# A change to a kernel

A Trainium2 kernel in raw Bass. Each change is traced through the code before it is run; then its result is given, and at the end why.

## The inputs

From the reference program:

~~~python
kernel_name = 'mk_decoder_postln_d1_seqx_r8_e6f4ec'
~~~

The reference program's inputs, by name, type and shape:

~~~text
x: float32 [8, 100, 512]
ctx_4096: float32 [8, 1444, 512]
L0_attn_Lambda_ri: float32 [64, 2]
L0_attn_p_ri: float32 [64, 2]
L0_attn_q_ri: float32 [64, 2]
L0_attn_Vc_ri: float32 [64, 64, 2]
L0_attn_Ct_ri: float32 [1, 64, 2]
L0_attn_Bp: float32 [64, 1]
L0_attn_D: float32 [1]
L0_attn_log_step: float32 [1]
L0_xattn_Wq: float32 [512, 4096]
L0_xattn_Wk: float32 [512, 512]
L0_xattn_Wv: float32 [512, 512]
L0_xattn_Wo: float32 [4096, 512]
L0_ffn_w1: float32 [1376, 512]
L0_ffn_w3: float32 [1376, 512]
L0_ffn_w2: float32 [512, 1376]
L0_ffn_lora_A1: float32 [16, 512]
L0_ffn_lora_B1: float32 [1376, 16]
L0_ffn_lora_A3: float32 [16, 512]
L0_ffn_lora_B3: float32 [1376, 16]
L0_ffn_lora_A2: float32 [16, 1376]
L0_ffn_lora_B2: float32 [512, 16]
~~~

## The kernel

This version passes the check below. Parts that the changes do not touch are left out, as marked.

~~~python
import math
from contextlib import ExitStack
import numpy as np
import concourse.bass as bass
from concourse import mybir
FP32 = mybir.dt.float32
FP16 = mybir.dt.float16
BF16 = mybir.dt.bfloat16
ALU = mybir.AluOpType
ACT = mybir.ActivationFunctionType
AX = mybir.AxisListType
B, TOK, DM = 8, 100, 512
NTOK = B * TOK
CTX = 1444
KEYS = CTX + TOK
NH, NKV, HD = 32, 4, 128
G = NH // NKV
HID, RANK = 1376, 16
NST = 64
KC = DM // 128
EPS = 1e-5
LORA = 2.0
NCH = -(-KEYS // 128)
LASTK = KEYS - 128 * (NCH - 1)
NCT = -(-CTX // 128)
KT_N = KEYS // 4
GQ = G * TOK
HALF = GQ // 2
TH = NTOK // 2
SX = 32.0
SW = 512.0
SQ = 32.0
SP_LOG2 = 13
SO = 256.0
SG = 64.0
SR = 1024.0
def ch_rows(c):
    return 128 if c < NCH - 1 else LASTK
# ... lines 39 to 56 left out
def s4_and_queries(nc, dram):
    with ExitStack() as ctx:
        sb = lambda n, s, d=FP32: ctx.enter_context(nc.sbuf_tensor(n, s, d))
        sem = lambda n: ctx.enter_context(nc.semaphore(n))
# ... lines 61 to 89 left out
        ring = ctx.enter_context(nc.psum_tensor("a_ring", [128, 2, 2, 512], FP32))
        pmisc = ctx.enter_context(nc.psum_tensor("a_misc", [128, 4, 512], FP32))
# ... lines 92 to 169 left out
        def _(dve):
            link = split_chain(dve, s["dve_chain"])
            V = nc.vector
# ... lines 173 to 265 left out
        def _(act):
            A = nc.scalar
# ... lines 268 to 294 left out
        def _(pe):
            T = nc.tensor
# ... lines 297 to 353 left out
PARTS = ((0, 0), (0, 1), (1, 0))
# ... lines 355 to 365 left out
def pair_plan(last):
    plan, n = [], 0
    for bb in range(2):
        for tasks in batch_tasks(not (last and bb == 1)):
            plan.append([(t, n + i) for i, t in enumerate(tasks)])
            n += len(tasks)
    return plan, n
PLAN, NTASK = pair_plan(False)
PLAN_LAST, _ = pair_plan(True)
def number_of(plan, what):
    return next(n for step in plan for t, n in step if t == what[0] and what[1] <= n < what[2])
def attention(nc, dram):
    with ExitStack() as ctx:
        sb = lambda n, s, d=FP32: ctx.enter_context(nc.sbuf_tensor(n, s, d))
        sem = lambda n: ctx.enter_context(nc.semaphore(n))
        ident, identh = sb("b_ident", [128, 128]), sb("b_identh", [128, 128], BF16)
        ones = sb("ones", [128, 1])
# ... lines 383 to 386 left out
        kt = sb("kt", [128, 2, 2, KEYS], FP16)
        v16 = sb("v16", [128, 2, 2, NCH, 512], FP16)
        q16 = sb("q16", [128, 2, 2, GQ], FP16)
        sc = sb("sc", [128, NCH, GQ])
        p32 = sb("p32", [128, 4, GQ])
        rm, acc, o32 = sb("rm", [128, GQ]), sb("acc", [128, GQ]), sb("o32", [128, GQ])
        ost = sb("ost", [128, 2, 2, GQ], FP16)
        m32, r32 = sb("m32", [TOK, G]), sb("r32", [TOK, G])
        mh, ml = sb("mh", [TOK, G], BF16), sb("ml", [TOK, G], BF16)
        rh, rl = sb("rh", [TOK, G], FP16), sb("rl", [TOK, G], FP16)
        pair = ctx.enter_context(nc.psum_tensor("pair", [128, 2, 2, 512], FP32))
        pv = ctx.enter_context(nc.psum_tensor("pv", [128, 2, 512], FP32))
        misc = ctx.enter_context(nc.psum_tensor("misc", [128, 2, 512], FP32))
        w32 = sc[:, :, :].rearrange("p c n -> p (c n)")[:, 0:2 * KC * 512].rearrange("p (w c n) -> p w c n", w=2, c=KC)
        pp = sc[:, :, :].bitcast(FP16)
        names = ("const_in", "wk_in", "wv_in", "w_hi", "w_lo", "const_set", "s_mm", "s_copied", "rm_done", "sum_mm", "small",
                 "r_done", "rb_mm", "on_done", "o_copied", "o_hi", "o_lo", "max_mm", "m_done", "mb_mm", "sub_done",
                 "exp_done", "p_hi", "p_lo", "acc_done", "pv_mm", "task_mm", "task_hi", "task_lo",
                 "lat_in0", "lat_in1", "q_in0", "q_in1", "out0", "out1", "cn0", "cn1", "cn2")
        s = {n: sem("b_" + n) for n in names}
        lat_in, q_in, outs = ((s[n + "0"], s[n + "1"]) for n in ("lat_in", "q_in", "out"))
        cn_in = (s["cn0"], s["cn1"], s["cn2"])
        def p_part(part, c, r0, r1, c0, c1):
            return pp[r0:r1, c, GQ * part + c0:GQ * part + c1]
        def two(ap):
            return ap.rearrange("p (a n) -> p a n", a=2)
        def task_bank(task, n):
            kind, nxt, h, i = task
            bank = misc[:, (NTASK0 + n) % 2, :]
            if kind == "K":
                return bank[:, 0:KT_N]
            if kind == "V":
                return bank[0:ch_rows(i), :]
            r = min(128, CTX - 128 * i)
            return bank.rearrange("p (c n) -> p c n", c=KC)[:, :, 0:r]
        def task_dst(task, bpar, hpar, part):
            kind, nxt, h, i = task
            if kind == "K":
                return kt[:, hpar, part, KT_N * i:KT_N * (i + 1)]
            if kind == "V":
                return v16[0:ch_rows(i), bpar, part, i, :]
            r = min(128, CTX - 128 * i)
            return ctxt[:, bpar, part, :, 128 * i:128 * i + r]
        def task_scale(task):
            return SX if task[0] == "T" else SQ / (SX * SW)
# ... lines 432 to 435 left out
        def _(sp):
            ctx_rows = dram["ctx"]
            def load_tile(b, t):
                r = min(128, CTX - 128 * t)
                src = ctx_rows[bass.ds(b, 1), 128 * t:128 * t + r, :].rearrange("o p d -> (o p) d")
                sp.dma_start(cnat[0:r, t % 3, :], src).then_inc(cn_in[t % 3], 16)
            def load_rows(b, par):
                for part in range(2):
                    sp.dma_start(ctxt[:, par, part, :, CTX:KEYS],
                                 dram["x1t_d"][part, :, :, bass.ds(b * TOK, TOK)]).then_inc(lat_in[par], 16)
            def load_q(gs, par):
                for part in range(2):
                    sp.dma_start(q16[:, par, part, :],
                                 dram["q_d"][part, bass.ds(gs, 1), :, :].rearrange("o p n -> (o p) n")).then_inc(q_in[par], 16)
            def tile_number(plan, bb, t):
                return next(n for step in plan[4 * bb:4 * bb + 4] for task, n in step if task[0] == "T" and task[3] == t)
            for par in range(2):
                sp.dma_start(ident[64 * par:64 * (par + 1), :], dram["ident"][64 * par:64 * (par + 1), :]).then_inc(outs[par], 16)
            sp.dma_start(w32[:, 0], dram["wk"].rearrange("(c p) n -> p c n", c=KC)).then_inc(s["wk_in"], 16)
            for t in range(3):
                load_tile(0, t)
            sp.dma_start(w32[:, 1], dram["wv"].rearrange("(c p) n -> p c n", c=KC)).then_inc(s["wv_in"], 16)
            load_rows(0, 0)
            load_q(0, 0)
            load_q(1, 1)
            for t in range(3, NCT):
                sp.wait_ge(s["task_mm"], t - 2)
                load_tile(0, t)
            sp.wait_ge(s["task_mm"], NCT)
            for t in range(3):
                load_tile(1, t)
            def body(it, plan, last):
                for st in range(8):
                    bb, h, gs = st // 4, st % 4, 8 * it + st
                    b = 2 * it + bb
                    has_next = not (last and bb == 1)
                    base = NTASK0 + NTASK * it
                    if h == 0 and has_next:
                        sp.wait_ge(s["task_mm"], base + plan[st][0][1])
                        load_rows(b + 1, (bb + 1) % 2)
                    if h in (0, 1) and has_next:
                        for t in (range(3, 9) if h == 0 else range(9, NCT)):
                            sp.wait_ge(s["task_mm"], base + tile_number(plan, bb, t - 3) + 1)
                            load_tile(b + 1, t)
                    if h == 3 and not last:
                        sp.wait_ge(s["task_mm"], base + tile_number(plan, bb, NCT - 1) + 1)
                        for t in range(3):
                            load_tile(b + 2, t)
                    if not (last and st >= 6):
                        sp.wait_ge(s["s_mm"], NCH * (gs + 1))
                        load_q(gs + 2, st % 2)
                    sp.wait_ge(s["o_lo"], gs + 1)
                    for part in range(2):
                        sp.dma_start(dram["o_d"][part, h, bass.ds(b, 1), :, :].rearrange("o p n -> (o p) n"),
                                     ost[:, st % 2, part, :]).then_inc(outs[st % 2], 16)
            with sp.Fori(0, B // 2 - 1) as it:
                body(it, PLAN, False)
            body(B // 2 - 1, PLAN_LAST, True)
            for par in range(2):
                sp.wait_ge(outs[par], 16 + 32 * (NKV * B // 2))
        @block.tensor
        def _(pe):
            T = nc.tensor
            def do_task(task, n, idx, bpar, hpar, waits=()):
                kind, nxt, h, i = task
                if waits:
                    for sm, v in waits:
                        pe.wait_ge(sm, v)
                if not isinstance(idx, int) or idx >= 2:
                    pe.wait_ge(s["task_lo"], idx - 1)
                out = task_bank(task, n)
                if kind == "T":
                    for c in range(KC):
                        mm = T.transpose(misc[:, (NTASK0 + n) % 2, 128 * c:128 * (c + 1)], cnat[:, i % 3, 128 * c:128 * (c + 1)], ident[:])
                else:
                    k = 0
                    for wp, xp in PARTS:
                        for c in range(KC):
                            if kind == "K":
                                lhs, rhs = wk16[:, wp, c, HD * h:HD * (h + 1)], ctxt[:, bpar, xp, c, KT_N * i:KT_N * (i + 1)]
                            else:
                                lhs, rhs = ctxt[:, bpar, xp, c, 128 * i:128 * i + ch_rows(i)], wv16[:, wp, c, :]
                            mm = T.matmul(out, lhs, rhs, start=(k == 0), stop=(k == 11))
                            k += 1
                mm.then_inc(s["task_mm"], 1)
            def scores_chunks(gs, par):
                for c in range(NCH):
                    if c == 0 and not (isinstance(gs, int) and gs == 0):
                        pe.wait_ge(s["sub_done"], NCH * gs)
                    if c >= 2:
                        pe.wait_ge(s["s_copied"], NCH * gs + c - 1)
                    r = ch_rows(c)
                    for kp, qp in PARTS:
                        for hf in range(2):
                            mm = T.matmul(pair[0:r, c % 2, hf, 0:HALF], kt[:, par, kp, 128 * c:128 * c + r],
                                          q16[:, par, qp, HALF * hf:HALF * (hf + 1)], start=(kp == 0 and qp == 0), stop=(kp == 1))
                    mm.then_inc(s["s_mm"], 1)
            def broadcast(cols, to):
                for g in range(G):
                    for part in range(2):
                        mm = T.matmul(pair[:, to, g // 4, TOK * (g % 4):TOK * (g % 4 + 1)],
                                      cols[part][:, g:g + 1].to_broadcast([TOK, 128]), identh[0:TOK, 0:TOK],
                                      start=(part == 0), stop=(part == 1))
                return mm
            for par in range(2):
                pe.wait_ge(outs[par], 16)
            for n, task in enumerate(prologue_tasks):
                kind, i = task[0], task[3]
# ... lines 544 to 546 left out
                elif kind == "V":
                    waits.append((s["task_lo"], i + 1 if i < NCT else NCT))
                    if i == 0:
                        waits.append((s["w_lo"], 2))
                    if i == NCT - 1:
                        waits.append((lat_in[0], 32))
                do_task(task, n - NTASK0, n, 0, 0, waits)
            pe.wait_ge(s["const_set"], 3)
            pe.wait_ge(q_in[0], 32)
            pe.wait_ge(s["task_lo"], NTASK0)
            scores_chunks(0, 0)
            do_task(PLAN[0][0][0], 0, NTASK0, 0, 1)
            def body(it, plan, last):
                base = NTASK0 + NTASK * it
                for st in range(8):
                    bb, h, gs = st // 4, st % 4, 8 * it + st
                    final = last and st == 7
                    def side(k, tasks, nst):
                        task, n = tasks[k]
                        nbb, kind, i = nst // 4, task[0], task[3]
                        bpar = (nbb + task[1]) % 2
                        waits = []
                        nb = 2 * it + nbb + 1
                        if kind == "T":
                            waits.append((cn_in[i % 3], 64 * nb + 16 * (i // 3 + 1)))
                        if kind == "V":
                            t = min(i, NCT - 1)
                            tn = next(m for step in plan[4 * nbb:4 * nbb + 4] for tk, m in step if tk[0] == "T" and tk[3] == t)
                            waits.append((s["task_lo"], base + tn + 1))
                        if kind == "K" and task[1] == 1 and i == 0:
                            tn = next(m for step in plan[4 * nbb:4 * nbb + 4] for tk, m in step if tk[0] == "T" and tk[3] == NCT - 1)
                            waits.append((s["task_lo"], base + tn + 1))
                            waits.append((lat_in[bpar], 32 * it + 32 * ((nbb + 1) // 2 + 1)))
                        do_task(task, n, base + n, bpar, (nst + 1) % 2, waits)
                    tasks = plan[st]
                    pe.wait_ge(s["rm_done"], (NCH - 1) * (gs + 1))
                    pe.wait_ge(s["s_copied"], NCH * (gs + 1))
                    for g in range(G):
                        mm = T.transpose(pair[0:TOK, 1, g // 4, 128 * (g % 4):128 * (g % 4 + 1)], rm[:, TOK * g:TOK * (g + 1)], ident[:])
                    mm.then_inc(s["max_mm"], 1)
                    if len(tasks) > 1:
                        side(1, tasks, st)
                    pe.wait_ge(s["m_done"], gs + 1)
                    broadcast((mh, ml), 0).then_inc(s["mb_mm"], 1)
                    for k in range(2, len(tasks)):
                        side(k, tasks, st)
                    if h == 0:
                        pe.wait_ge(s["task_lo"], base + plan[st][0][1])
                    for c in range(NCH):
                        pe.wait_ge(s["p_lo"], NCH * gs + c + 1)
                        r = ch_rows(c)
                        for vp, pt in PARTS:
                            for hf in range(2):
                                mm = T.matmul(pv[:, hf, 0:HALF], v16[0:r, bb, vp, c, HD * h:HD * (h + 1)],
                                              p_part(pt, c, 0, r, HALF * hf, HALF * (hf + 1)),
                                              start=(c == 0 and vp == 0 and pt == 0), stop=(c == NCH - 1 and vp == 1))
                    mm.then_inc(s["pv_mm"], 1)
                    nst = st + 1
                    if not final:
                        pe.wait_ge(q_in[nst % 2], 32 * (4 * it + nst // 2 + 1))
                        keys_end = max(n for (t, n) in tasks if t[0] == "K") + 1
                        pe.wait_ge(s["task_lo"], base + keys_end)
                        scores_chunks(gs + 1, nst % 2)
                        pe.wait_ge(s["s_copied"], NCH * (gs + 1) + NCH - 1)
                    else:
                        pe.wait_ge(s["sub_done"], NCH * (gs + 1))
                    pe.wait_ge(s["acc_done"], (NCH - 1) * (gs + 1))
                    for g in range(G):
                        mm = T.matmul(pair[0:TOK, 1, 0, HALF + g:HALF + g + 1], acc[:, TOK * g:TOK * (g + 1)], ones[:], start=True, stop=True)
                    mm.then_inc(s["sum_mm"], 1)
                    if not final:
                        if nst < 8:
                            if plan[nst]:
                                side(0, plan[nst], nst)
                        else:
                            do_task(PLAN[0][0][0], NTASK, base + NTASK, 0, 1)
                        pe.wait_ge(s["s_copied"], NCH * (gs + 2))
                    pe.wait_ge(s["r_done"], gs + 1)
                    broadcast((rh, rl), 0).then_inc(s["rb_mm"], 1)
            with pe.Fori(0, B // 2 - 1) as it:
                body(it, PLAN, False)
            body(B // 2 - 1, PLAN_LAST, True)
        @block.scalar
        def _(act):
            A = nc.scalar
            def hi(task, n, idx, bpar, hpar):
                act.wait_ge(s["task_mm"], idx + 1)
                A.mul(task_dst(task, bpar, hpar, 0), task_bank(task, n), task_scale(task)).then_inc(s["task_hi"], 1)
            def copies(gs):
                for c in range(NCH):
                    act.wait_ge(s["s_mm"], NCH * gs + c + 1)
                    r = ch_rows(c)
                    A.copy(two(sc[0:r, c, :]), pair[0:r, c % 2, :, 0:HALF]).then_inc(s["s_copied"], 1)
            for w in range(2):
                act.wait_ge(s[("wk_in", "wv_in")[w]], 16)
                A.mul((wk16, wv16)[w][:, 0], w32[:, w], SW).then_inc(s["w_hi"], 1)
            for n, task in enumerate(prologue_tasks):
                hi(task, n - NTASK0, n, 0, 0)
            copies(0)
            hi(PLAN[0][0][0], 0, NTASK0, 0, 1)
            act.wait_ge(s["const_set"], 3)
            def body(it, plan, last):
                base = NTASK0 + NTASK * it
                for st in range(8):
                    gs = 8 * it + st
                    final = last and st == 7
                    def side(k, tasks, nst):
                        task, n = tasks[k]
                        hi(task, n, base + n, (nst // 4 + task[1]) % 2, (nst + 1) % 2)
                    tasks = plan[st]
                    if len(tasks) > 1:
                        side(1, tasks, st)
                    def p_high(c):
                        r = ch_rows(c)
                        act.wait_ge(s["exp_done"], NCH * gs + c + 1)
                        A.copy(p_part(0, c, 0, r, 0, GQ), p32[0:r, c % 4, :]).then_inc(s["p_hi"], 1)
                    for c in range(NCH):
                        r = ch_rows(c)
                        act.wait_ge(s["sub_done"], NCH * gs + c + 1)
                        if c >= 4:
                            act.wait_ge(s["p_lo"], NCH * gs + c - 3)
                            act.wait_ge(s["acc_done"], (NCH - 1) * gs + max(1, c - 4))
                        A.activation(p32[0:r, c % 4, :], sc[0:r, c, :], ACT.Exp, bias=ebias[0:r, :],
                                     scale=1.0 / (SQ * SQ * math.sqrt(HD))).then_inc(s["exp_done"], 1)
                        if c >= 1:
                            p_high(c - 1)
                        if 2 <= c + 1 < len(tasks):
                            side(c + 1, tasks, st)
                    p_high(NCH - 1)
                    for k in range(NCH + 1, len(tasks)):
                        side(k, tasks, st)
                    act.wait_ge(s["pv_mm"], gs + 1)
                    A.mul(two(o32[:]), pv[:, :, 0:HALF], SO / (2.0 ** SP_LOG2 * SQ * SR)).then_inc(s["o_copied"], 1)
                    nst = st + 1
                    if not final:
                        copies(gs + 1)
                        if nst < 8:
                            if plan[nst]:
                                side(0, plan[nst], nst)
                        else:
                            hi(PLAN[0][0][0], NTASK, base + NTASK, 0, 1)
                    act.wait_ge(s["on_done"], gs + 1)
                    act.wait_ge(outs[st % 2], 16 + 32 * (4 * it + st // 2))
                    A.copy(ost[:, st % 2, 0, :], o32[:]).then_inc(s["o_hi"], 1)
            with act.Fori(0, B // 2 - 1) as it:
                body(it, PLAN, False)
            body(B // 2 - 1, PLAN_LAST, True)
        @block.vector
        def _(dve):
            V = nc.vector
            def lo(task, n, idx, bpar, hpar):
                dve.wait_ge(s["task_hi"], idx + 1)
                V.scalar_tensor_tensor(task_dst(task, bpar, hpar, 1), task_bank(task, n), task_scale(task),
                                       task_dst(task, bpar, hpar, 0), ALU.mult, ALU.subtract).then_inc(s["task_lo"], 1)
            def running_max(gs):
                for c in range(1, NCH):
                    r = ch_rows(c)
                    dve.wait_ge(s["s_copied"], NCH * gs + c + 1)
                    if c >= 2:
                        dve.wait_ge(s["rm_done"], (NCH - 1) * gs + c - 1)
                    V.tensor_tensor(rm[0:r, :], sc[0:r, 0, :] if c == 1 else rm[0:r, :], sc[0:r, c, :], ALU.max).then_inc(s["rm_done"], 1)
            V.memset(ebias[:], SP_LOG2 * math.log(2.0)).then_inc(s["const_set"], 1)
            V.memset(ones[:], 2.0 ** -SP_LOG2).then_inc(s["const_set"], 1)
            for par in range(2):
                dve.wait_ge(outs[par], 16)
            V.tensor_copy(identh[:], ident[:]).then_inc(s["const_set"], 1)
            for w in range(2):
                dve.wait_ge(s["w_hi"], w + 1)
                w16 = (wk16, wv16)[w]
                V.scalar_tensor_tensor(w16[:, 1].rearrange("p c n -> p (c n)"), w32[:, w].rearrange("p c n -> p (c n)"), SW,
                                       w16[:, 0].rearrange("p c n -> p (c n)"), ALU.mult, ALU.subtract).then_inc(s["w_lo"], 1)
            for n, task in enumerate(prologue_tasks):
                lo(task, n - NTASK0, n, 0, 0)
            running_max(0)
            lo(PLAN[0][0][0], 0, NTASK0, 0, 1)
            def body(it, plan, last):
                base = NTASK0 + NTASK * it
                for st in range(8):
                    gs = 8 * it + st
                    final = last and st == 7
                    def side(k, tasks, nst):
                        task, n = tasks[k]
                        lo(task, n, base + n, (nst // 4 + task[1]) % 2, (nst + 1) % 2)
                    tasks = plan[st]
                    dve.wait_ge(s["max_mm"], gs + 1)
                    V.tensor_reduce(m32[:], pair[0:TOK, 1, :, :].rearrange("p a (g k) -> p (a g) k", k=128), AX.X, ALU.max).then_inc(s["small"], 1)
                    dve.wait_ge(s["small"], 4 * gs + 1)
                    V.tensor_copy(mh[:], m32[:]).then_inc(s["small"], 1)
                    dve.wait_ge(s["small"], 4 * gs + 2)
                    V.tensor_tensor(ml[:], m32[:], mh[:], ALU.subtract).then_inc(s["m_done"], 1)
                    if len(tasks) > 1:
                        side(1, tasks, st)
                    def p_low(c):
                        r = ch_rows(c)
                        dve.wait_ge(s["p_hi"], NCH * gs + c + 1)
                        V.tensor_tensor(p_part(1, c, 0, r, 0, GQ), p32[0:r, c % 4, :], p_part(0, c, 0, r, 0, GQ), ALU.subtract).then_inc(s["p_lo"], 1)
                    dve.wait_ge(s["mb_mm"], gs + 1)
                    for c in range(NCH):
                        r = ch_rows(c)
                        V.tensor_tensor(two(sc[0:r, c, :]), two(sc[0:r, c, :]), pair[0:r, 0, :, 0:HALF], ALU.subtract).then_inc(s["sub_done"], 1)
                        if c >= 2:
                            p_low(c - 2)
                        if 2 <= c + 1 < len(tasks):
                            side(c + 1, tasks, st)
                    p_low(NCH - 2)
                    p_low(NCH - 1)
                    for k in range(NCH + 1, len(tasks)):
                        side(k, tasks, st)
                    if not final:
                        running_max(gs + 1)
                    dve.wait_ge(s["sum_mm"], gs + 1)
                    V.reciprocal(r32[:], pair[0:TOK, 1, 0, HALF:HALF + G]).then_inc(s["small"], 1)
                    dve.wait_ge(s["small"], 4 * gs + 3)
                    V.tensor_scalar(rh[:], r32[:], SR, None, ALU.mult).then_inc(s["small"], 1)
                    dve.wait_ge(s["small"], 4 * gs + 4)
                    V.scalar_tensor_tensor(rl[:], r32[:], SR, rh[:], ALU.mult, ALU.subtract).then_inc(s["r_done"], 1)
                    nst = st + 1
                    if not final:
                        if nst < 8:
                            if plan[nst]:
                                side(0, plan[nst], nst)
                        else:
                            lo(PLAN[0][0][0], NTASK, base + NTASK, 0, 1)
                    dve.wait_ge(s["rb_mm"], gs + 1)
                    dve.wait_ge(s["o_copied"], gs + 1)
                    V.tensor_tensor(two(o32[:]), two(o32[:]), pair[:, 0, :, 0:HALF], ALU.mult).then_inc(s["on_done"], 1)
            with dve.Fori(0, B // 2 - 1) as it:
                body(it, PLAN, False)
            body(B // 2 - 1, PLAN_LAST, True)
        @block.gpsimd
        def _(pool):
            P = nc.gpsimd
            def body(it):
                for st in range(8):
                    gs = 8 * it + st
                    for c in range(1, NCH):
                        r = ch_rows(c)
                        pool.wait_ge(s["exp_done"], NCH * gs + c + 1)
                        if c >= 2:
                            pool.wait_ge(s["acc_done"], (NCH - 1) * gs + c - 1)
                        P.tensor_tensor(acc[0:r, :], p32[0:r, 0, :] if c == 1 else acc[0:r, :], p32[0:r, c % 4, :], ALU.add).then_inc(s["acc_done"], 1)
                    pool.wait_ge(s["o_hi"], gs + 1)
                    P.tensor_tensor(ost[:, st % 2, 1, :], o32[:], ost[:, st % 2, 0, :], ALU.subtract).then_inc(s["o_lo"], 1)
            with pool.Fori(0, B // 2) as it:
                body(it)
HT = -(-HID // 128)
HCUTS = ((0, 512), (512, 1024), (1024, HID))
# ... lines 794 to 796 left out
    tasks = []
# ... lines 798 to 804 left out
PREP = prep_tasks()
def ffn_phase(nc, dram):
    with ExitStack() as ctx:
        sb = lambda n, s, d=FP32: ctx.enter_context(nc.sbuf_tensor(n, s, d))
        sem = lambda n: ctx.enter_context(nc.semaphore(n))
# ... lines 810 to 838 left out
        ps = ctx.enter_context(nc.psum_tensor("ps_c", [128, 8, 512], FP32))
# ... lines 840 to 846 left out
        NP = len(PREP)
# ... lines 848 to 879 left out
            def body(j, last=False):
                sp.wait_ge(s["wo_lo"], 2 * j + 1)
                load_wo(2 * j + 1, 1)
                if not last:
                    sp.wait_ge(s["wo_lo"], 2 * j + 2)
                    load_wo(2 * j + 2, 0)
                    for sl in range(2):
                        sp.wait_ge(s["wo_mm"], 2 * j + sl + 1)
                        load_o(2 * j + 2 + sl, sl)
# ... lines 889 to 895 left out
        def _(pe):
            T = nc.tensor
# ... lines 898 to 937 left out
            def body(j):
                for sl in range(2):
                    pe.wait_ge(s["wo_lo"], 2 * j + sl + 1)
                    pe.wait_ge(o_in[sl], 32 * j + 32)
                    for g in range(G):
                        for m in range(KC):
                            for wp, op in PARTS:
                                for hf in range(2):
                                    mm = T.matmul(ps[:, 2 * m + hf, 0:TH], wo16[:, sl, wp, g, 128 * m:128 * (m + 1)],
                                                  o16[:, sl, op, 4 * hf:4 * hf + 4, TOK * g:TOK * (g + 1)], start=False, stop=False)
                    mm.then_inc(s["wo_mm"], 1)
# ... lines 949 to 991 left out
        def _(act):
            A = nc.scalar
# ... lines 994 to 1034 left out
        def _(dve):
            V = nc.vector
# ... lines 1037 to 1066 left out
            def normalise(n, b, ready, used, bank, scale, done):
                dve.wait_ge(ready, b + 1)
                V.scalar_tensor_tensor(z[:, b % 2], bank, scale, xr[:, b, :], ALU.mult, ALU.add).then_inc(used, 1)
                dve.wait_ge(used, b + 1)
                layernorm_rows(nc, dve, s["sqrt_in"], s["sqrt_out"], link, z[:, b % 2], stats[:], mv[:, n, :],
                               ve[:, n:n + 1], std[:, n:n + 1], rstd[:, n:n + 1], tmp1[:], n)
                V.tensor_scalar(xr[:, b, :], z[:, b % 2], mv[:, n, 0:1], rstd[:, n:n + 1], ALU.subtract, ALU.mult).then_inc(done, 1)
# ... lines 1074 to 1096 left out
def build(nc, dram):
    scratch = lambda n, s, d=FP32: nc.dram_tensor(n, s, d).ap()
# ... lines 1099 to 1106 left out
_INS = {"x": "x", "ctx_4096": "ctx", "L0_attn_Lambda_ri": "lam", "L0_attn_p_ri": "p", "L0_attn_q_ri": "q",
# ... lines 1108 to 1121 left out
def kernel(**inputs):
# ... lines 1123 to 1127 left out
    arrays, dram = {}, {}
    given = {short: inputs[name] for name, short in _INS.items()} | shape_tables()
    for short, a in given.items():
        a = _np.ascontiguousarray(a)
        arrays[f"in_{short}_dram"] = a
        dram[short] = nc.dram_tensor(f"in_{short}_dram", a.shape, _mybir.dt.from_np(a.dtype), kind="ExternalInput").ap()
    dram["out"] = nc.dram_tensor("out_0_dram", (B, TOK, DM), FP32, kind="ExternalOutput").ap()
# ... lines 1135 to 1138 left out
~~~

## The check

Each version is built for the chip and then run in the instruction-level simulator with its race detector on. The run must end, and the outputs must be finite and agree with the reference within bounds. A version can fail by a data race, a semaphore race, a deadlock, NaN or inf, wrong values, a read of memory that it has not written, or a refusal by the build. The simulator fills memory that was never written with NaN and refuses most reads of bytes that still belong to an earlier tile.

## Change 1, to the kernel above

~~~diff
--- before.py
+++ after.py
@@ -372,8 +372,15 @@
     return plan, n
 PLAN, NTASK = pair_plan(False)
 PLAN_LAST, _ = pair_plan(True)
-def number_of(plan, what):
-    return next(n for step in plan for t, n in step if t == what[0] and what[1] <= n < what[2])
+TASK_TIME = {"K": 0.8, "V": 1.1, "T": 0.4}
+AHEAD = 3
+def serving(tasks):
+    at, t = {}, 0.0
+    for k in range(2, len(tasks)):
+        t += TASK_TIME[tasks[k][0][0]]
+        at.setdefault(min(NCH - 3, int(t)), []).append(k)
+    lag = max([0] + list(at)) + 1
+    return at, max(lag, 4)
 def attention(nc, dram):
     with ExitStack() as ctx:
         sb = lambda n, s, d=FP32: ctx.enter_context(nc.sbuf_tensor(n, s, d))
@@ -389,6 +396,7 @@
         q16 = sb("q16", [128, 2, 2, GQ], FP16)
         sc = sb("sc", [128, NCH, GQ])
         p32 = sb("p32", [128, 4, GQ])
+        mb = sb("mb", [128, GQ])
         rm, acc, o32 = sb("rm", [128, GQ]), sb("acc", [128, GQ]), sb("o32", [128, GQ])
         ost = sb("ost", [128, 2, 2, GQ], FP16)
         m32, r32 = sb("m32", [TOK, G]), sb("r32", [TOK, G])
@@ -399,8 +407,8 @@
         misc = ctx.enter_context(nc.psum_tensor("misc", [128, 2, 512], FP32))
         w32 = sc[:, :, :].rearrange("p c n -> p (c n)")[:, 0:2 * KC * 512].rearrange("p (w c n) -> p w c n", w=2, c=KC)
         pp = sc[:, :, :].bitcast(FP16)
-        names = ("const_in", "wk_in", "wv_in", "w_hi", "w_lo", "const_set", "s_mm", "s_copied", "rm_done", "sum_mm", "small",
-                 "r_done", "rb_mm", "on_done", "o_copied", "o_hi", "o_lo", "max_mm", "m_done", "mb_mm", "sub_done",
+        names = ("const_in", "wk_in", "wv_in", "w_hi", "w_lo", "const_set", "s_mm", "s_copied", "rm_done", "sum_mm", "max_step", "r_step",
+                 "r_done", "rb_mm", "on_done", "o_copied", "o_hi", "o_lo", "max_mm", "m_done", "mb_mm", "mb_copied", "sub_done",
                  "exp_done", "p_hi", "p_lo", "acc_done", "pv_mm", "task_mm", "task_hi", "task_lo",
                  "lat_in0", "lat_in1", "q_in0", "q_in1", "out0", "out1", "cn0", "cn1", "cn2")
         s = {n: sem("b_" + n) for n in names}
@@ -464,10 +472,18 @@
             sp.wait_ge(s["task_mm"], NCT)
             for t in range(3):
                 load_tile(1, t)
+            def store(it, st):
+                sp.wait_ge(s["o_lo"], 8 * it + st + 1)
+                for part in range(2):
+                    sp.dma_start(dram["o_d"][part, st % 4, bass.ds(2 * it + st // 4, 1), :, :].rearrange("o p n -> (o p) n"),
+                                 ost[:, st % 2, part, :]).then_inc(outs[st % 2], 16)
             def body(it, plan, last):
                 for st in range(8):
                     bb, h, gs = st // 4, st % 4, 8 * it + st
                     b = 2 * it + bb
+                    if not (last and st >= 6):
+                        sp.wait_ge(s["s_mm"], NCH * (gs + 1))
+                        load_q(gs + 2, st % 2)
                     has_next = not (last and bb == 1)
                     base = NTASK0 + NTASK * it
                     if h == 0 and has_next:
@@ -481,13 +497,9 @@
                         sp.wait_ge(s["task_mm"], base + tile_number(plan, bb, NCT - 1) + 1)
                         for t in range(3):
                             load_tile(b + 2, t)
-                    if not (last and st >= 6):
-                        sp.wait_ge(s["s_mm"], NCH * (gs + 1))
-                        load_q(gs + 2, st % 2)
-                    sp.wait_ge(s["o_lo"], gs + 1)
-                    for part in range(2):
-                        sp.dma_start(dram["o_d"][part, h, bass.ds(b, 1), :, :].rearrange("o p n -> (o p) n"),
-                                     ost[:, st % 2, part, :]).then_inc(outs[st % 2], 16)
+                    if st > 0:
+                        store(it, st - 1)
+                store(it, 7)
             with sp.Fori(0, B // 2 - 1) as it:
                 body(it, PLAN, False)
             body(B // 2 - 1, PLAN_LAST, True)
@@ -518,22 +530,21 @@
                             mm = T.matmul(out, lhs, rhs, start=(k == 0), stop=(k == 11))
                             k += 1
                 mm.then_inc(s["task_mm"], 1)
-            def scores_chunks(gs, par):
-                for c in range(NCH):
-                    if c == 0 and not (isinstance(gs, int) and gs == 0):
-                        pe.wait_ge(s["sub_done"], NCH * gs)
-                    if c >= 2:
-                        pe.wait_ge(s["s_copied"], NCH * gs + c - 1)
-                    r = ch_rows(c)
-                    for kp, qp in PARTS:
-                        for hf in range(2):
-                            mm = T.matmul(pair[0:r, c % 2, hf, 0:HALF], kt[:, par, kp, 128 * c:128 * c + r],
-                                          q16[:, par, qp, HALF * hf:HALF * (hf + 1)], start=(kp == 0 and qp == 0), stop=(kp == 1))
-                    mm.then_inc(s["s_mm"], 1)
-            def broadcast(cols, to):
+            def scores_chunk(gs, par, c):
+                if c == 0 and not (isinstance(gs, int) and gs == 0):
+                    pe.wait_ge(s["mb_copied"], gs)
+                if c >= 2:
+                    pe.wait_ge(s["s_copied"], NCH * gs + c - 1)
+                r = ch_rows(c)
+                for kp, qp in PARTS:
+                    for hf in range(2):
+                        mm = T.matmul(pair[0:r, c % 2, hf, 0:HALF], kt[:, par, kp, 128 * c:128 * c + r],
+                                      q16[:, par, qp, HALF * hf:HALF * (hf + 1)], start=(kp == 0 and qp == 0), stop=(kp == 1))
+                mm.then_inc(s["s_mm"], 1)
+            def broadcast(cols, banks):
                 for g in range(G):
                     for part in range(2):
-                        mm = T.matmul(pair[:, to, g // 4, TOK * (g % 4):TOK * (g % 4 + 1)],
+                        mm = T.matmul(banks[:, g // 4, TOK * (g % 4):TOK * (g % 4 + 1)],
                                       cols[part][:, g:g + 1].to_broadcast([TOK, 128]), identh[0:TOK, 0:TOK],
                                       start=(part == 0), stop=(part == 1))
                 return mm
@@ -554,7 +565,8 @@
             pe.wait_ge(s["const_set"], 3)
             pe.wait_ge(q_in[0], 32)
             pe.wait_ge(s["task_lo"], NTASK0)
-            scores_chunks(0, 0)
+            for c in range(NCH):
+                scores_chunk(0, 0, c)
             do_task(PLAN[0][0][0], 0, NTASK0, 0, 1)
             def body(it, plan, last):
                 base = NTASK0 + NTASK * it
@@ -578,6 +590,9 @@
                             waits.append((s["task_lo"], base + tn + 1))
                             waits.append((lat_in[bpar], 32 * it + 32 * ((nbb + 1) // 2 + 1)))
                         do_task(task, n, base + n, bpar, (nst + 1) % 2, waits)
+                    def reciprocals_out():
+                        pe.wait_ge(s["r_done"], gs)
+                        broadcast((rh, rl), pv).then_inc(s["rb_mm"], 1)
                     tasks = plan[st]
                     pe.wait_ge(s["rm_done"], (NCH - 1) * (gs + 1))
                     pe.wait_ge(s["s_copied"], NCH * (gs + 1))
@@ -587,11 +602,18 @@
                     if len(tasks) > 1:
                         side(1, tasks, st)
                     pe.wait_ge(s["m_done"], gs + 1)
-                    broadcast((mh, ml), 0).then_inc(s["mb_mm"], 1)
+                    broadcast((mh, ml), pair[:, 0, :, :]).then_inc(s["mb_mm"], 1)
                     for k in range(2, len(tasks)):
                         side(k, tasks, st)
+                        if k == 2 and st > 0:
+                            reciprocals_out()
+                    if len(tasks) < 3:
+                        reciprocals_out()
+                    if st > 0:
+                        pe.wait_ge(s["on_done"], gs)
                     if h == 0:
                         pe.wait_ge(s["task_lo"], base + plan[st][0][1])
+                    nst = st + 1
                     for c in range(NCH):
                         pe.wait_ge(s["p_lo"], NCH * gs + c + 1)
                         r = ch_rows(c)
@@ -600,29 +622,27 @@
                                 mm = T.matmul(pv[:, hf, 0:HALF], v16[0:r, bb, vp, c, HD * h:HD * (h + 1)],
                                               p_part(pt, c, 0, r, HALF * hf, HALF * (hf + 1)),
                                               start=(c == 0 and vp == 0 and pt == 0), stop=(c == NCH - 1 and vp == 1))
-                    mm.then_inc(s["pv_mm"], 1)
-                    nst = st + 1
-                    if not final:
-                        pe.wait_ge(q_in[nst % 2], 32 * (4 * it + nst // 2 + 1))
-                        keys_end = max(n for (t, n) in tasks if t[0] == "K") + 1
-                        pe.wait_ge(s["task_lo"], base + keys_end)
-                        scores_chunks(gs + 1, nst % 2)
-                        pe.wait_ge(s["s_copied"], NCH * (gs + 1) + NCH - 1)
-                    else:
-                        pe.wait_ge(s["sub_done"], NCH * (gs + 1))
-                    pe.wait_ge(s["acc_done"], (NCH - 1) * (gs + 1))
-                    for g in range(G):
-                        mm = T.matmul(pair[0:TOK, 1, 0, HALF + g:HALF + g + 1], acc[:, TOK * g:TOK * (g + 1)], ones[:], start=True, stop=True)
-                    mm.then_inc(s["sum_mm"], 1)
+                        if c == NCH - 1:
+                            mm.then_inc(s["pv_mm"], 1)
+                        if not final:
+                            if c == 0:
+                                pe.wait_ge(q_in[nst % 2], 32 * (4 * it + nst // 2 + 1))
+                                keys_end = max(n for (t, n) in tasks if t[0] == "K") + 1
+                                pe.wait_ge(s["task_lo"], base + keys_end)
+                            scores_chunk(gs + 1, nst % 2, c)
                     if not final:
                         if nst < 8:
                             if plan[nst]:
                                 side(0, plan[nst], nst)
                         else:
                             do_task(PLAN[0][0][0], NTASK, base + NTASK, 0, 1)
-                        pe.wait_ge(s["s_copied"], NCH * (gs + 2))
-                    pe.wait_ge(s["r_done"], gs + 1)
-                    broadcast((rh, rl), 0).then_inc(s["rb_mm"], 1)
+                    pe.wait_ge(s["acc_done"], (NCH - 1) * (gs + 1))
+                    pe.wait_ge(s["o_copied"], gs + 1)
+                    for g in range(G):
+                        mm = T.matmul(pv[0:TOK, 0, HALF + g:HALF + g + 1], acc[:, TOK * g:TOK * (g + 1)], ones[:], start=True, stop=True)
+                    mm.then_inc(s["sum_mm"], 1)
+                pe.wait_ge(s["r_done"], 8 * it + 8)
+                broadcast((rh, rl), pv).then_inc(s["rb_mm"], 1)
             with pe.Fori(0, B // 2 - 1) as it:
                 body(it, PLAN, False)
             body(B // 2 - 1, PLAN_LAST, True)
@@ -632,17 +652,17 @@
             def hi(task, n, idx, bpar, hpar):
                 act.wait_ge(s["task_mm"], idx + 1)
                 A.mul(task_dst(task, bpar, hpar, 0), task_bank(task, n), task_scale(task)).then_inc(s["task_hi"], 1)
-            def copies(gs):
-                for c in range(NCH):
-                    act.wait_ge(s["s_mm"], NCH * gs + c + 1)
-                    r = ch_rows(c)
-                    A.copy(two(sc[0:r, c, :]), pair[0:r, c % 2, :, 0:HALF]).then_inc(s["s_copied"], 1)
+            def copy_scores(gs, c):
+                act.wait_ge(s["s_mm"], NCH * gs + c + 1)
+                r = ch_rows(c)
+                A.copy(two(sc[0:r, c, :]), pair[0:r, c % 2, :, 0:HALF]).then_inc(s["s_copied"], 1)
             for w in range(2):
                 act.wait_ge(s[("wk_in", "wv_in")[w]], 16)
                 A.mul((wk16, wv16)[w][:, 0], w32[:, w], SW).then_inc(s["w_hi"], 1)
             for n, task in enumerate(prologue_tasks):
                 hi(task, n - NTASK0, n, 0, 0)
-            copies(0)
+            for c in range(NCH):
+                copy_scores(0, c)
             hi(PLAN[0][0][0], 0, NTASK0, 0, 1)
             act.wait_ge(s["const_set"], 3)
             def body(it, plan, last):
@@ -653,13 +673,20 @@
                     def side(k, tasks, nst):
                         task, n = tasks[k]
                         hi(task, n, base + n, (nst // 4 + task[1]) % 2, (nst + 1) % 2)
-                    tasks = plan[st]
-                    if len(tasks) > 1:
-                        side(1, tasks, st)
+                    def output_high(st):
+                        act.wait_ge(s["on_done"], 8 * it + st + 1)
+                        act.wait_ge(outs[st % 2], 16 + 32 * (4 * it + st // 2))
+                        A.copy(ost[:, st % 2, 0, :], o32[:]).then_inc(s["o_hi"], 1)
                     def p_high(c):
                         r = ch_rows(c)
                         act.wait_ge(s["exp_done"], NCH * gs + c + 1)
                         A.copy(p_part(0, c, 0, r, 0, GQ), p32[0:r, c % 4, :]).then_inc(s["p_hi"], 1)
+                    tasks = plan[st]
+                    at, lag = serving(tasks)
+                    if len(tasks) > 1:
+                        side(1, tasks, st)
+                    act.wait_ge(s["mb_mm"], gs + 1)
+                    A.copy(two(mb[:]), pair[:, 0, :, 0:HALF]).then_inc(s["mb_copied"], 1)
                     for c in range(NCH):
                         r = ch_rows(c)
                         act.wait_ge(s["sub_done"], NCH * gs + c + 1)
@@ -670,24 +697,27 @@
                                      scale=1.0 / (SQ * SQ * math.sqrt(HD))).then_inc(s["exp_done"], 1)
                         if c >= 1:
                             p_high(c - 1)
-                        if 2 <= c + 1 < len(tasks):
-                            side(c + 1, tasks, st)
+                        for k in at.get(c, ()):
+                            side(k, tasks, st)
+                        if c == 2 and st > 0:
+                            output_high(st - 1)
+                        if not final and c >= lag:
+                            copy_scores(gs + 1, c - lag)
                     p_high(NCH - 1)
-                    for k in range(NCH + 1, len(tasks)):
-                        side(k, tasks, st)
+                    if not final:
+                        for c in range(NCH - lag, NCH):
+                            copy_scores(gs + 1, c)
                     act.wait_ge(s["pv_mm"], gs + 1)
                     A.mul(two(o32[:]), pv[:, :, 0:HALF], SO / (2.0 ** SP_LOG2 * SQ * SR)).then_inc(s["o_copied"], 1)
                     nst = st + 1
                     if not final:
-                        copies(gs + 1)
                         if nst < 8:
                             if plan[nst]:
                                 side(0, plan[nst], nst)
                         else:
                             hi(PLAN[0][0][0], NTASK, base + NTASK, 0, 1)
-                    act.wait_ge(s["on_done"], gs + 1)
-                    act.wait_ge(outs[st % 2], 16 + 32 * (4 * it + st // 2))
-                    A.copy(ost[:, st % 2, 0, :], o32[:]).then_inc(s["o_hi"], 1)
+                    if st == 7:
+                        output_high(st)
             with act.Fori(0, B // 2 - 1) as it:
                 body(it, PLAN, False)
             body(B // 2 - 1, PLAN_LAST, True)
@@ -698,13 +728,12 @@
                 dve.wait_ge(s["task_hi"], idx + 1)
                 V.scalar_tensor_tensor(task_dst(task, bpar, hpar, 1), task_bank(task, n), task_scale(task),
                                        task_dst(task, bpar, hpar, 0), ALU.mult, ALU.subtract).then_inc(s["task_lo"], 1)
-            def running_max(gs):
-                for c in range(1, NCH):
-                    r = ch_rows(c)
-                    dve.wait_ge(s["s_copied"], NCH * gs + c + 1)
-                    if c >= 2:
-                        dve.wait_ge(s["rm_done"], (NCH - 1) * gs + c - 1)
-                    V.tensor_tensor(rm[0:r, :], sc[0:r, 0, :] if c == 1 else rm[0:r, :], sc[0:r, c, :], ALU.max).then_inc(s["rm_done"], 1)
+            def running_max(gs, c):
+                r = ch_rows(c)
+                dve.wait_ge(s["s_copied"], NCH * gs + c + 1)
+                if c >= 2:
+                    dve.wait_ge(s["rm_done"], (NCH - 1) * gs + c - 1)
+                V.tensor_tensor(rm[0:r, :], sc[0:r, 0, :] if c == 1 else rm[0:r, :], sc[0:r, c, :], ALU.max).then_inc(s["rm_done"], 1)
             V.memset(ebias[:], SP_LOG2 * math.log(2.0)).then_inc(s["const_set"], 1)
             V.memset(ones[:], 2.0 ** -SP_LOG2).then_inc(s["const_set"], 1)
             for par in range(2):
@@ -717,7 +746,8 @@
                                        w16[:, 0].rearrange("p c n -> p (c n)"), ALU.mult, ALU.subtract).then_inc(s["w_lo"], 1)
             for n, task in enumerate(prologue_tasks):
                 lo(task, n - NTASK0, n, 0, 0)
-            running_max(0)
+            for c in range(1, NCH):
+                running_max(0, c)
             lo(PLAN[0][0][0], 0, NTASK0, 0, 1)
             def body(it, plan, last):
                 base = NTASK0 + NTASK * it
@@ -728,38 +758,52 @@
                         task, n = tasks[k]
                         lo(task, n, base + n, (nst // 4 + task[1]) % 2, (nst + 1) % 2)
                     tasks = plan[st]
-                    dve.wait_ge(s["max_mm"], gs + 1)
-                    V.tensor_reduce(m32[:], pair[0:TOK, 1, :, :].rearrange("p a (g k) -> p (a g) k", k=128), AX.X, ALU.max).then_inc(s["small"], 1)
-                    dve.wait_ge(s["small"], 4 * gs + 1)
-                    V.tensor_copy(mh[:], m32[:]).then_inc(s["small"], 1)
-                    dve.wait_ge(s["small"], 4 * gs + 2)
-                    V.tensor_tensor(ml[:], m32[:], mh[:], ALU.subtract).then_inc(s["m_done"], 1)
-                    if len(tasks) > 1:
-                        side(1, tasks, st)
+                    at, lag = serving(tasks)
+                    def subtract(c):
+                        r = ch_rows(c)
+                        V.tensor_tensor(sc[0:r, c, :], sc[0:r, c, :], mb[0:r, :], ALU.subtract).then_inc(s["sub_done"], 1)
                     def p_low(c):
                         r = ch_rows(c)
                         dve.wait_ge(s["p_hi"], NCH * gs + c + 1)
                         V.tensor_tensor(p_part(1, c, 0, r, 0, GQ), p32[0:r, c % 4, :], p_part(0, c, 0, r, 0, GQ), ALU.subtract).then_inc(s["p_lo"], 1)
-                    dve.wait_ge(s["mb_mm"], gs + 1)
+                    def reciprocals(gs):
+                        dve.wait_ge(s["sum_mm"], gs + 1)
+                        V.reciprocal(r32[:], pv[0:TOK, 0, HALF:HALF + G]).then_inc(s["r_step"], 1)
+                        dve.wait_ge(s["r_step"], 2 * gs + 1)
+                        V.tensor_scalar(rh[:], r32[:], SR, None, ALU.mult).then_inc(s["r_step"], 1)
+                        dve.wait_ge(s["r_step"], 2 * gs + 2)
+                        V.scalar_tensor_tensor(rl[:], r32[:], SR, rh[:], ALU.mult, ALU.subtract).then_inc(s["r_done"], 1)
+                    def normalise(gs):
+                        dve.wait_ge(s["rb_mm"], gs + 1)
+                        V.tensor_tensor(two(o32[:]), two(o32[:]), pv[:, :, 0:HALF], ALU.mult).then_inc(s["on_done"], 1)
+                    dve.wait_ge(s["max_mm"], gs + 1)
+                    V.tensor_reduce(m32[:], pair[0:TOK, 1, :, :].rearrange("p a (g k) -> p (a g) k", k=128), AX.X, ALU.max).then_inc(s["max_step"], 1)
+                    dve.wait_ge(s["max_step"], 2 * gs + 1)
+                    V.tensor_copy(mh[:], m32[:]).then_inc(s["max_step"], 1)
+                    dve.wait_ge(s["max_step"], 2 * gs + 2)
+                    V.tensor_tensor(ml[:], m32[:], mh[:], ALU.subtract).then_inc(s["m_done"], 1)
+                    if st > 0:
+                        reciprocals(gs - 1)
+                    if len(tasks) > 1:
+                        side(1, tasks, st)
+                    dve.wait_ge(s["mb_copied"], gs + 1)
+                    for c in range(AHEAD):
+                        subtract(c)
                     for c in range(NCH):
-                        r = ch_rows(c)
-                        V.tensor_tensor(two(sc[0:r, c, :]), two(sc[0:r, c, :]), pair[0:r, 0, :, 0:HALF], ALU.subtract).then_inc(s["sub_done"], 1)
-                        if c >= 2:
-                            p_low(c - 2)
-                        if 2 <= c + 1 < len(tasks):
-                            side(c + 1, tasks, st)
-                    p_low(NCH - 2)
+                        if c + AHEAD < NCH:
+                            subtract(c + AHEAD)
+                        if c >= 1:
+                            p_low(c - 1)
+                        for k in at.get(c, ()):
+                            side(k, tasks, st)
+                        if c == 0 and st > 0:
+                            normalise(gs - 1)
+                        if not final and c - lag - 1 >= 1:
+                            running_max(gs + 1, c - lag - 1)
                     p_low(NCH - 1)
-                    for k in range(NCH + 1, len(tasks)):
-                        side(k, tasks, st)
                     if not final:
-                        running_max(gs + 1)
-                    dve.wait_ge(s["sum_mm"], gs + 1)
-                    V.reciprocal(r32[:], pair[0:TOK, 1, 0, HALF:HALF + G]).then_inc(s["small"], 1)
-                    dve.wait_ge(s["small"], 4 * gs + 3)
-                    V.tensor_scalar(rh[:], r32[:], SR, None, ALU.mult).then_inc(s["small"], 1)
-                    dve.wait_ge(s["small"], 4 * gs + 4)
-                    V.scalar_tensor_tensor(rl[:], r32[:], SR, rh[:], ALU.mult, ALU.subtract).then_inc(s["r_done"], 1)
+                        for c in range(max(1, NCH - lag - 1), NCH):
+                            running_max(gs + 1, c)
                     nst = st + 1
                     if not final:
                         if nst < 8:
@@ -767,15 +811,18 @@
                                 side(0, plan[nst], nst)
                         else:
                             lo(PLAN[0][0][0], NTASK, base + NTASK, 0, 1)
-                    dve.wait_ge(s["rb_mm"], gs + 1)
-                    dve.wait_ge(s["o_copied"], gs + 1)
-                    V.tensor_tensor(two(o32[:]), two(o32[:]), pair[:, 0, :, 0:HALF], ALU.mult).then_inc(s["on_done"], 1)
+                    if st == 7:
+                        reciprocals(gs)
+                        normalise(gs)
             with dve.Fori(0, B // 2 - 1) as it:
                 body(it, PLAN, False)
             body(B // 2 - 1, PLAN_LAST, True)
         @block.gpsimd
         def _(pool):
             P = nc.gpsimd
+            def output_low(it, st):
+                pool.wait_ge(s["o_hi"], 8 * it + st + 1)
+                P.tensor_tensor(ost[:, st % 2, 1, :], o32[:], ost[:, st % 2, 0, :], ALU.subtract).then_inc(s["o_lo"], 1)
             def body(it):
                 for st in range(8):
                     gs = 8 * it + st
@@ -785,8 +832,9 @@
                         if c >= 2:
                             pool.wait_ge(s["acc_done"], (NCH - 1) * gs + c - 1)
                         P.tensor_tensor(acc[0:r, :], p32[0:r, 0, :] if c == 1 else acc[0:r, :], p32[0:r, c % 4, :], ALU.add).then_inc(s["acc_done"], 1)
-                    pool.wait_ge(s["o_hi"], gs + 1)
-                    P.tensor_tensor(ost[:, st % 2, 1, :], o32[:], ost[:, st % 2, 0, :], ALU.subtract).then_inc(s["o_lo"], 1)
+                        if c == 3 and st > 0:
+                            output_low(it, st - 1)
+                output_low(it, 7)
             with pool.Fori(0, B // 2) as it:
                 body(it)
 HT = -(-HID // 128)
~~~

### Trace

1. Hunks in order.
- `number_of` goes; `serving` and `AHEAD` arrive.
- New SBUF `mb` [128, 800] fp32, 3200 B per partition.
- Semaphore `small` splits into `max_step` and `r_step`; `mb_copied` is new.
- SP: `load_q` moves to the step's start; `store(it, st-1)` comes one step late, with `store(it, 7)` after the steps.
- PE: scores go chunk by chunk between the pv chunks; sums and the reciprocal broadcast move from `pair` to `pv`; `on_done` is a new wait.
- ACT: copies the max broadcast to `mb`; score copies lag by `lag`; `output_high` is a step late.
- DVE: subtracts from `mb`, three chunks ahead; reciprocals, normalise and running max move.
- Pool: `output_low(st-1)` after chunk 3.

2. Space. Printed tensors: kt 12352, v16 53248, q16 6400, sc 41600, p32 12800, rm/acc/o32 9600, ost 6400. The unprinted declarations (ctxt, wk16, wv16, cnat) have indices that suggest about 49408 + 16384 + 6144. With the small tensors this is near 215240, and 218440 with `mb`. The former already exceeds 208 KiB (212992), so for this passing kernel the reserve is evidently not taken in full; 224 KiB is 229376. At most about 10.9 KB remain. PSUM: pair 4 banks, pv 2, misc 2, unchanged.

3. `serving`, by hand. Four K tasks with k=2,3 give t=0.8, 1.6, so at={0:[2],1:[3]}, lag=4. A long list clamps at 10, so lag=11. Every k from 2 appears once, ascending, in the same order on ACT and DVE. Score copies: the loop does 0..12-lag, the tail 13-lag..12. Running max: the loop does 1..11-lag, the tail from max(1, 12-lag). Both cover without gap, also at lag=11. An empty list gives lag 4.

4. PSUM `pair`. Does chunk 0 of gs+1 overwrite the max broadcast? `pe.wait_ge(s["mb_copied"], gs)` with argument gs+1 needs gs+1 copies, so ACT has read bank row 0. Chunk 1 overwrites the transposed maxima in row 1; PE already waited `m_done` gs+1, which follows the `tensor_reduce` through `max_step`. Chunk c≥2 waits `s_copied` for c-2. ACT reads row (c-1)%2 while PE writes row c%2: different banks.

5. `sc` is shared by scores and p. Can `copy_scores(gs+1, c)` destroy p chunk c before pv reads it? PE issues pv chunk c, then score chunk c with the `s_mm` increment. The Trainium skill (TensorE) states that matmuls complete in program order, so the increment covers the pv read. p_low's accesses precede through `p_lo`. The old all-chunks `sub_done` wait, which guarded the max broadcast in `pair`, is replaced soundly by `mb_copied`; for `sc`, `p_lo` for chunk c lies behind its subtract and exp.

6. `pv` now has several uses. pv chunks, then ACT's mul (`o_copied`), then sums in columns 400..407 after PE waits `o_copied`; DVE's reciprocal after `sum_mm`; broadcast into columns 0..399 after `r_done`; normalise after `rb_mm`; next pv after `on_done`. Sums use one start=True matmul per column, so cleared bits cost nothing. No two engines touch a bank together. At st=0 the `on_done` wait is absent: is that open in trip 1? ACT's `output_high(7)` waits `on_done` 8it+8 before the next step's exp, whose `p_hi` leads to `p_lo`, which PE waits before pv chunk 0. Ordered.

7. Removed wait: DVE `o_copied` before normalise. PE waits `o_copied` gs+1 before the sums, and `rb_mm` follows, so it is implied. `o32` at the next ACT mul: could Pool still be reading it for step gs-1? ACT at c=12 waited `acc_done` 12gs+8, an accumulation of chunk 8 that Pool issues after `output_low`. Each Q7 core serves its queue in order, as the skill says, and that accumulation needs all cores. Covered.

8. `p32` and `acc` across steps. exp c=0 of gs rewrites the slot of chunk 12. `pv_mm` covers p_low; for Pool, PE waited `acc_done` 12gs before the previous sums, and ACT waits `mb_mm` after that. Pool's write of acc chunk 1 needs exp of gs, hence also follows the sum matmuls. `mb` is rewritten only after ACT saw all `sub_done` of the previous step.

9. Counts. `max_step`: 2gs+1, 2gs+2. `r_step`: the same, with gs-1 passed in and shadowed. At gs=1, reciprocals(0) wait sum_mm 1, r_step 1, 2; PE waits r_done 1; normalise waits rb_mm 1; pv waits on_done 1. At gs=8: step 7's tail already did r_done 8, rb_mm 8, and st=0 skips. In PE, `if len(tasks) < 3: reciprocals_out()` lacks st>0: would st=0 double it? `keys_end` needs K tasks each non-final step, and 1544/386 means four K tasks a head, so plan[0] should have at least 3, though `batch_tasks` is left out. With empty tasks at the final st=7 the call is wanted. One broadcast per step.

10. Cycle between side tasks and copies? PE issues all sides before pv. ACT's first score copy comes at c=lag, past the last side at max(at). DVE's running max comes one iteration later again. ACT exp c needs subtract c, done at DVE iteration c-3, and p_lo c-3, done at iteration c-3. PE's chunk c needs copy c-2 at ACT iteration c-2+lag, while DVE's p_low needs only ACT p_hi. PE waits `on_done` before pv; DVE gives it at iteration 0 after at[0]'s sides, and PE has issued the broadcast after k=2. Sides 3 and up wait only for older tasks and loads. No cycle.

11. Output chain: ACT c=2 waits `on_done` gs (DVE iteration 0); exp 3 follows, then Pool chunk 3, then `output_low`. ACT does not wait for Pool until c=5 and beyond, which requires `acc_done` only after `o_hi` was already given. Fine.

12. SP. `store(st-1)` sits behind step st's tile loads. `output_high(5)` at step 6 needs store(3), behind the load waiting for tile 5's transpose. The T placement is in the left-out `batch_tasks`; the h==0 range 3..8 points to early steps. `output_high(6)` needs store(4), behind tile 8; h=3's K tasks need all tiles first, and K index 0 runs at the end of step 6. `load_q(gs+2)` after `s_mm` 13(gs+1) overwrites only q of gs. Each store on `outs` follows the o_hi that waited for store st-2, so no two share a wait. Last trip: 16+32*16 on each parity agrees with 16 stores.

13. Operands. `broadcast(…, pv)` and `pair[:, 0, :, :]` both index as [partition, bank, column]. Subtract has two SBUF fp32 inputs from partition 0; Pool touches no PSUM. `mb` is written over all 128 rows and 800 columns before `mb_copied`. `small` has no printed user left in attention; `number_of` has none printed.

14. Weighing: no fault found. The riskiest new access is the score copy into `sc` over live p data, closed by `mm.then_inc(s["s_mm"], 1)` after pv chunk c in PE order. What remains is left-out task placement. The forecast is a pass.

Verdict before the run: it passes the check (chance of passing: 83 in 100).

### Result

The version passed the check.

## Why change 1 passed

A near version deadlocked:

~~~text
DeadlockException: Deadlock detected!
simulate(): machine quiescent with 15 timeline(s) still parked — deadlock:
  Core 0: PE waits for DVE, DVE waits for ACT, ACT waits for PE.
  The program has branches, so an instruction said to be still to come may never run.
  Core 0: PE is stuck at I-2407 (Matmult, kernel.py:521): b_task_lo (Sem162) is 33 and must be >= 34. DVE I-10780 (TensorScalarPtr, kernel.py:729) adds 1 on each pass of its loop, and DVE is stuck in that loop at I-10809; 133 more instructions would add to it.
[cut]
~~~

From that version to this one:

~~~diff
--- before.py
+++ after.py
@@ -793,5 +793,6 @@
                         if c + AHEAD < NCH:
                             subtract(c + AHEAD)
-                        p_low(c)
+                        if c >= 1:
+                            p_low(c - 1)
                         for k in at.get(c, ()):
                             side(k, tasks, st)
@@ -800,4 +801,5 @@
                         if not final and c - lag - 1 >= 1:
                             running_max(gs + 1, c - lag - 1)
+                    p_low(NCH - 1)
                     if not final:
                         for c in range(max(1, NCH - lag - 1), NCH):
~~~

The order could most easily have broken on the new placement of `side`. ACT, in iteration c, issues `p_high(c - 1)` and then the sides in `at.get(c, ())`. DVE now issues `p_low(c - 1)` before its sides of the same c. That wait is met before ACT starts those sides, so each `lo` can follow its `hi`.

In the near version DVE waited in `p_low(c)` first. `p_hi` for c comes only in ACT iteration c+1, after ACT's sides of iteration c. `do_task` for idx waits for `task_lo` idx-1. With three sides in one iteration, the third transpose therefore needs the first side's `lo`, which stands behind `p_low(c)`.

The message fits: `b_task_lo` is 33 and must be at least 34, so idx is 35. With the prologue likely 12 T, 13 V and 4 K (29 tasks), that is task 6 of `PLAN[0]`. After four K tasks, `serving` puts T tasks 4, 5 and 6 at t = 2.0, 2.4, 2.8, all in c=2. DVE lacks `lo` of task 4, ACT likely waits for `task_mm` of task 6, and PE waits for DVE. The added `p_low(NCH - 1)` finishes chunk 12. The rule comes from the code; the message gives the cycle.

On a chip. No chip run of this version is shown, and a pass in the simulator leaves that open.

The trace in hindsight. The forecast was right, but step 10, which should have decided it, never compared `p_low`'s place with the sides on ACT. Its "Sides 3 and up wait only for older tasks and loads" is where the near version's cycle runs: the older task's `lo` is on DVE. Step 3 tried only four K tasks, the clamp and an empty list, not three T tasks in one iteration.

Step 11, "ACT does not wait for Pool until c=5 and beyond", is false: at c=4 ACT waits for `(NCH - 1) * gs + max(1, c - 4)`, one accumulation of this step. Nothing breaks, since chunk 1 precedes `output_low`.

Steps 9, 10 and 12 rest partly on the left-out `batch_tasks`, step 2 on unprinted declarations. The pass settles those doubts for the check.

To carry over. When paired work is interleaved by iteration on two engines, compare each wait's position with the shared side tasks on both engines, using an iteration that holds more tasks than the two-slot ring allows ahead.
